# Per-batch split of the key/value set-up in a gated cross-attention and FFN kernel, with tensor-engine warm-up matmuls and weight decoding moved between engines

A Trainium2 kernel in raw Bass, reviewed for correctness before it was run.

## The reference

~~~python
import numpy as np
import jax
import jax.numpy as jnp
def _softmax(x, axis=-1):
    return jax.nn.softmax(x, axis=axis)
def _gelu(x):
    return jax.nn.gelu(x, approximate=True)
def _silu(x):
    return jax.nn.silu(x)
def _sigmoid(x):
    return jax.nn.sigmoid(x)
def _layernorm(x, axis=-1, eps=1e-05):
    m = jnp.mean(x, axis=axis, keepdims=True)
    v = jnp.var(x, axis=axis, keepdims=True)
    return (x - m) / jnp.sqrt(v + eps)
def _scatter_add(tgt, idx, src, axis=0):
    return tgt.at[idx].add(src)
def _segment_sum(src, seg, n):
    return jax.ops.segment_sum(src, seg, n)
kernel_name = 'mk_flamingo_gated_d1_seqx_r4_97c036'
def setup_inputs(seed: int=0):
    np.random.seed(seed)
    _w = jnp.asarray
    def _rec_inputs():
        import jax
        import jax.numpy as jnp
        _rk = jax.random.key(seed)
        x = 7.22e-05 + 1 * jax.random.normal(jax.random.fold_in(_rk, 1), (2, 1024, 256), jnp.float32)
        _lenS = 1024 - jax.random.randint(jax.random.fold_in(_rk, 7), (2,), 0, max(1, 1024 // 4) + 1, jnp.int32)
        _lenS2 = 77 - jax.random.randint(jax.random.fold_in(_rk, 8), (2,), 0, max(1, 77 // 4) + 1, jnp.int32)
        _ctx_1024P = jax.random.normal(jax.random.fold_in(_rk, 11), (2, 16, 256), jnp.float32)
        _ctx_1024c = jax.random.dirichlet(jax.random.fold_in(_rk, 511), 0.3 * jnp.ones((16,), jnp.float32), (2, 77))
        _ctx_1024t = jnp.einsum('bsk,bkd->bsd', _ctx_1024c, _ctx_1024P)
        _ctx_1024t = _ctx_1024t * jax.lax.rsqrt(jnp.mean(jnp.square(_ctx_1024t)) + 1e-12) * 0.953939
        ctx_1024 = 4.13588e-05 + 0.999923 * (_ctx_1024t + 0.3 * jax.random.normal(jax.random.fold_in(_rk, 611), (2, 77, 256), jnp.float32))
        _validS = jnp.arange(1024)[None, :] < _lenS[:, None]
        _validS2 = jnp.arange(77)[None, :] < _lenS2[:, None]
        _causal = jnp.tril(jnp.ones((1024, 1024), dtype=bool))
        mask_BxS2_bk0 = jnp.logical_not(jnp.broadcast_to(_validS2[:, :], (2, 77)))
        _g = jax.random.normal(jax.random.fold_in(_rk, 9001), (2, 1), jnp.float32)
        _g = jnp.sign(_g) * jnp.maximum(jnp.abs(_g), 1.0) + (_g == 0) * 1.0
        g_xattn = _g[0]
        g_ffn = _g[1]
        return (x, ctx_1024, mask_BxS2_bk0, g_xattn, g_ffn)
    x, ctx_1024, mask_BxS2_bk0, g_xattn, g_ffn = _rec_inputs()
    def _L0_xattn_setup():
        import jax, jax.numpy as jnp
        import numpy as np
        B, LQ, LK = (4, 512, 512)
        DQ = DK = DV = DH = 256
        def _xavier(key, shape):
            fan_out, fan_in = shape
            bound = float(np.sqrt(6.0 / (fan_in + fan_out)))
            return jax.random.uniform(key, shape, jnp.float32, -bound, bound)
        key = jax.random.key(seed)
        ks = jax.random.split(key, 6)
        query = jax.random.normal(ks[0], (B, LQ, DQ), jnp.float32)
        k_in = jax.random.normal(ks[1], (B, LK, DK), jnp.float32)
        key_mask = jax.random.randint(ks[2], (B, LK), 0, 2).astype(bool)
        Wk = _xavier(ks[3], (2 * DH, DK))
        bk = jnp.zeros((2 * DH,), jnp.float32)
        Wq = _xavier(ks[4], (DH, DQ))
        bq = jnp.zeros((DH,), jnp.float32)
        Wfc = _xavier(ks[5], (DV, DH))
        bfc = jnp.zeros((DV,), jnp.float32)
        return {'query': query, 'key': k_in, 'key_mask': key_mask, 'Wq': Wq, 'bq': bq, 'Wk': Wk, 'bk': bk, 'Wfc': Wfc, 'bfc': bfc}
    _L0_xattn_all = _L0_xattn_setup()
    _L0_xattn_in = {k: v for k, v in _L0_xattn_all.items() if k in ('Wq', 'bq', 'Wk', 'bk', 'Wfc', 'bfc')}
    del _L0_xattn_all
    def _L0_ffn_setup():
        import jax, jax.numpy as jnp
        import numpy as np
        import math
        D_IN = 256
        FEATURES = (1024, 1024, 256)
        BATCH, SEQ = (8, 512)
        def _conn_dense(kernel_bool, x):
            w = jnp.where(kernel_bool, jnp.float32(1.0), jnp.float32(-1.0))
            return x @ w
        key = jax.random.key(seed)
        kx, kk0, kk1, kk2 = jax.random.split(key, 4)
        x = jax.random.normal(kx, (BATCH, SEQ, D_IN), dtype=jnp.float32)
        k0 = jax.random.randint(kk0, (2 * D_IN, FEATURES[0]), 0, 2).astype(jnp.bool_)
        k1 = jax.random.randint(kk1, (FEATURES[0], FEATURES[1]), 0, 2).astype(jnp.bool_)
        k2 = jax.random.randint(kk2, (FEATURES[1], FEATURES[2]), 0, 2).astype(jnp.bool_)
        s0 = jnp.asarray(1.0 / math.sqrt(2 * D_IN), dtype=jnp.float32)
        s1 = jnp.asarray(1.0 / math.sqrt(FEATURES[0]), dtype=jnp.float32)
        s2 = jnp.asarray(1.0 / math.sqrt(FEATURES[1]), dtype=jnp.float32)
        return {'x': x, 'k0': k0, 'k1': k1, 'k2': k2, 's0': s0, 's1': s1, 's2': s2}
    _L0_ffn_all = _L0_ffn_setup()
    _L0_ffn_in = {k: v for k, v in _L0_ffn_all.items() if k in ('k0', 'k1', 'k2', 's0', 's1', 's2')}
    del _L0_ffn_all
    return {'x': x, 'ctx_1024': ctx_1024, 'mask_BxS2_bk0': mask_BxS2_bk0, 'g_xattn': g_xattn, 'g_ffn': g_ffn, 'L0_xattn_Wq': _L0_xattn_in['Wq'], 'L0_xattn_bq': _L0_xattn_in['bq'], 'L0_xattn_Wk': _L0_xattn_in['Wk'], 'L0_xattn_bk': _L0_xattn_in['bk'], 'L0_xattn_Wfc': _L0_xattn_in['Wfc'], 'L0_xattn_bfc': _L0_xattn_in['bfc'], 'L0_ffn_k0': _L0_ffn_in['k0'], 'L0_ffn_k1': _L0_ffn_in['k1'], 'L0_ffn_k2': _L0_ffn_in['k2'], 'L0_ffn_s0': _L0_ffn_in['s0'], 'L0_ffn_s1': _L0_ffn_in['s1'], 'L0_ffn_s2': _L0_ffn_in['s2']}
def reference(x, ctx_1024, mask_BxS2_bk0, g_xattn, g_ffn, L0_xattn_Wq, L0_xattn_bq, L0_xattn_Wk, L0_xattn_bk, L0_xattn_Wfc, L0_xattn_bfc, L0_ffn_k0, L0_ffn_k1, L0_ffn_k2, L0_ffn_s0, L0_ffn_s1, L0_ffn_s2):
    import jax
    import jax.numpy as jnp
    def _L0_xattn_ref(query, key, key_mask, Wq, bq, Wk, bk, Wfc, bfc):
        import jax, jax.numpy as jnp
        import numpy as np
        B, LQ, LK = (4, 512, 512)
        DQ = DK = DV = DH = 256
        def _xavier(key, shape):
            fan_out, fan_in = shape
            bound = float(np.sqrt(6.0 / (fan_in + fan_out)))
            return jax.random.uniform(key, shape, jnp.float32, -bound, bound)
        bs, timesteps, _ = key.shape
        dim = DH
        q = query @ Wq.T + bq
        c = (key @ Wk.T + bk).reshape(bs, timesteps, 2, dim)
        k = c[:, :, 0]
        v = c[:, :, 1]
        scores = jnp.einsum('bqd,bkd->bqk', q, k)
        scores = jnp.where(key_mask[:, None, :], -jnp.inf, scores)
        attn = jax.nn.softmax(scores, axis=-1)
        out = jnp.einsum('bqk,bkd->bqd', attn, v)
        out = out @ Wfc.T + bfc
        return out
    def _L0_ffn_ref(x, k0, k1, k2, s0, s1, s2):
        import jax, jax.numpy as jnp
        import numpy as np
        import math
        D_IN = 256
        FEATURES = (1024, 1024, 256)
        BATCH, SEQ = (8, 512)
        def _conn_dense(kernel_bool, x):
            w = jnp.where(kernel_bool, jnp.float32(1.0), jnp.float32(-1.0))
            return x @ w
        h = jnp.concatenate([x, -x], axis=-1)
        h = s0 * _conn_dense(k0, h)
        h = jax.nn.relu(h) * 2
        h = s1 * _conn_dense(k1, h)
        h = jax.nn.relu(h) * 2
        h = s2 * _conn_dense(k2, h)
        return h
    x = x + jnp.tanh(g_xattn[0]) * _L0_xattn_ref(_layernorm(x, axis=-1), ctx_1024, mask_BxS2_bk0, L0_xattn_Wq, L0_xattn_bq, L0_xattn_Wk, L0_xattn_bk, L0_xattn_Wfc, L0_xattn_bfc)
    x = x + jnp.tanh(g_ffn[0]) * _L0_ffn_ref(_layernorm(x, axis=-1), L0_ffn_k0, L0_ffn_k1, L0_ffn_k2, L0_ffn_s0, L0_ffn_s1, L0_ffn_s2)
    return x
_drawn_inputs = setup_inputs
def setup_inputs(seed=0):
    import zlib
    import numpy as np
    out = dict(_drawn_inputs(seed))
    spreads = {'L0_xattn_bq': (0.0, 0.1), 'L0_xattn_bk': (0.0, 0.1), 'L0_xattn_bfc': (0.0, 0.1)}
    factors = {}
    for name, (base, spread) in spreads.items():
        noise = np.random.default_rng([zlib.crc32(name.encode()), seed]).standard_normal(out[name].shape)
        drawn = base * np.exp(spread * noise) if base else spread * noise
        out[name] = jnp.asarray(drawn.astype(out[name].dtype))
    for name, factor in factors.items():
        out[name] = (out[name] * factor).astype(out[name].dtype)
    return out
~~~

## The kernel before

This version passed the check below.

~~~python
from contextlib import ExitStack
import numpy as np
import concourse.bass as bass
from concourse import mybir
P = 128
B, S, D, L, H = 2, 1024, 256, 77, 1024
CHUNK = 512
NC = B * S // CHUNK
CB = S // CHUNK
T = CHUNK // P
KD = D // P
KH = H // P
BL = B * L
HB = 2 * KH
TB = 512 // D
HALVES = T // TB
HALF = CHUNK // HALVES
NF = 4
N_SCALE = 2.0 ** 10
W0_SCALE = 2.0 ** -4
W1_SCALE = 2.0 ** -10
OUT_SCALE = 4.0 / (N_SCALE * W0_SCALE * W1_SCALE)
MASKED = -1e30
EPS = 1e-5
RSTD_STEPS = 5
ATTEND_STEPS = 2 * (2 + RSTD_STEPS) + HALVES + 3
def flamingo_kernel(nc, x, xT, ctxT, wkT, wvT, wq, wfcT, bias_cols, bfc, mask, scalars, k0, k1, k2, out):
    f32, f16, u8, i32 = mybir.dt.float32, mybir.dt.float16, mybir.dt.uint8, mybir.dt.int32
    ALU, ACT, AX = mybir.AluOpType, mybir.ActivationFunctionType, mybir.AxisListType
    x_rows = x.rearrange("(c p t) d -> p c t d", c=NC, p=P)
    out_rows = out.rearrange("(c p t) d -> p c t d", c=NC, p=P)
    ctx = ExitStack()
    with ctx:
        def sb(name, shape, dt=f32):
            return ctx.enter_context(nc.sbuf_tensor(name, shape, dt))
        def sem(name):
            return ctx.enter_context(nc.semaphore(name))
        x_sb = sb("x_sb", [P, NC, T, D])
        xT_sb = sb("xT_sb", [P, KD, CHUNK])
        ctxT_sb = sb("ctxT_sb", [P, KD, BL])
        wkT_sb = sb("wkT_sb", [P, KD, D])
        wvT_sb = sb("wvT_sb", [P, KD, D])
        wq_sb = sb("wq_sb", [P, KD, D])
        wfcT_sb = sb("wfcT_sb", [P, KD, D])
        cols = sb("cols", [P, 6])
        bfc_sb = sb("bfc_sb", [L, D])
        mask_sb = sb("mask_sb", [P, BL], u8)
        scal = sb("scal", [P, 5])
        k0_sb = sb("k0_sb", [P, 2 * KD, H], u8)
        k1_sb = sb("k1_sb", [P, KH, H], u8)
        k2_sb = sb("k2_sb", [P, KH, D], u8)
        W0 = sb("W0", [P, KD, H], f16)
        W0_top = sb("W0_top", [P, KD, H], f16)
        W0_bottom = sb("W0_bottom", [P, KD, H], f16)
        W1 = sb("W1", [P, KH, H], f16)
        W2 = sb("W2", [P, KH, D], f16)
        ident = sb("ident", [P, P])
        ones = sb("ones", [P, P])
        wq_mean = sb("wq_mean", [P, 2, KD])
        wqc = sb("wqc", [P, KD, D])
        bq_wide = sb("bq_wide", [P, KD, P])
        KT = sb("KT", [P, KD, BL])
        VT = sb("VT", [P, KD, BL])
        G = sb("G", [P, KD, NC, L])
        key_bias = sb("key_bias", [P, NC, L])
        V2 = sb("V2", [L, NC, D])
        gates = sb("gates", [P, 2])
        gate_x = sb("gate_x", [P, NC])
        all_masked = sb("all_masked", [P, 4, B])
        signs = sb("signs", [P, 3, 2])
        weight_scale = sb("weight_scale", [P, 5])
        out_gate = sb("out_gate", [P, 3])
        stats = sb("stats", [P, T, 6])
        mean_var = sb("mean_var", [P, T, 2])
        var_eps = sb("var_eps", [P, T])
        std = sb("std", [P, T])
        rstd_guess = sb("rstd_guess", [P, T])
        newton = sb("newton", [P, 2, T])
        wait_bearer = sb("wait_bearer", [P, 1])
        rstd_q = sb("rstd_q", [P, T])
        scores = sb("scores", [P, T, L])
        neg_max = sb("neg_max", [P, T])
        probs = sb("probs", [P, T, L])
        prob_sum = sb("prob_sum", [P, T])
        row_scale = sb("row_scale", [P, 2, T])
        rstd_n = sb("rstd_n", [P, T])
        probsT = sb("probsT", [L, CHUNK])
        xn = sb("xn", [P, T, D])
        nT = [sb(f"nT_{h}", [P, KD, CHUNK], f16) for h in ("hi", "lo")]
        h1 = [sb(f"h1_{h}", [P, KH, CHUNK], f16) for h in ("hi", "lo")]
        h2 = [sb(f"h2_{h}", [P, KH, CHUNK], f16) for h in ("hi", "lo")]
        hid = [ctx.enter_context(nc.psum_tensor(f"hid{i}", [P, 512], f32)) for i in range(NF)]
        aux = [ctx.enter_context(nc.psum_tensor(f"aux{i}", [P, 512], f32)) for i in range(4)]
        ps_K, ps_V, ps_G, ps_qb = (h[:, 0:BL * n].rearrange("p (a b) -> p a b", a=n)
                                   for h, n in zip(hid, (KD, KD, KD, 1)))
        ps_V2 = aux[2]
        ps_scores = aux[0][:, 0:T * L].rearrange("p (t l) -> p t l", t=T)
        ps_probsT = [aux[1], aux[0]]
        ps_nT = [aux[h][:, :].rearrange("p (k n) -> p k n", k=KD) for h in range(HALVES)]
        ps_rows = [aux[2 + t // TB][:, (t % TB) * D:(t % TB + 1) * D] for t in range(T)]
        ctx_in, wk_in, wv_in, wq_in, wfc_in = sem("ctx_in"), sem("wk_in"), sem("wv_in"), sem("wq_in"), sem("wfc_in")
        cols_in, scal_in, mask_in, bfc_in = sem("cols_in"), sem("scal_in"), sem("mask_in"), sem("bfc_in")
        x_in = [sem(f"x_in{c}") for c in range(NC)]
        xT_in = sem("xT_in")
        k0_in, k1_in, k2_in = sem("k0_in"), [sem(f"k1_in{i}") for i in range(2)], sem("k2_in")
        ident_step = sem("ident_step")
        ones_set = sem("ones_set")
        setup_step = sem("setup_step")
        wqc_done, bq_wide_done = sem("wqc_done"), sem("bq_wide_done")
        kv_mm = sem("kv_mm")
        key_bias_done = sem("key_bias_done")
        KT_done, VT_done, G_done, V2_done = sem("KT_done"), sem("VT_done"), sem("G_done"), sem("V2_done")
        gates_done, weight_scale_done = sem("gates_done"), sem("weight_scale_done")
        W0_parts_done, W0_done, W1_done, W2_done = (sem("W0_parts_done"), sem("W0_done"),
                                                     sem("W1_done"), sem("W2_done"))
        attend_step = sem("attend_step")
        std_done = sem("std_done")
        scores_mm, neg_max_done, probs_done = sem("scores_mm"), sem("neg_max_done"), sem("probs_done")
        probsT_mm, probsT_done, values_mm = sem("probsT_mm"), sem("probsT_done"), sem("values_mm")
        xn_done, nT_mm, nT_hi_done, nT_lo_done = (sem("xn_done"), sem("nT_mm"), sem("nT_hi_done"),
                                                  sem("nT_lo_done"))
        hidden_mm, hi_done, lo_done = sem("hidden_mm"), sem("hi_done"), sem("lo_done")
        rows_mm, rows_done = sem("rows_mm"), sem("rows_done")
        stored = sem("stored")
        block = ctx.enter_context(nc.Block())
        def at(tensor, c):
            return tensor[:, c] if isinstance(c, int) else tensor[:, bass.ds(c, 1)]
        @block.sync
        def _(sp):
            sp.dma_start(ctxT_sb[:], ctxT).then_inc(ctx_in, 16)
            sp.dma_start(wkT_sb[:], wkT).then_inc(wk_in, 16)
            sp.dma_start(wq_sb[:], wq).then_inc(wq_in, 16)
            sp.dma_start(x_sb[:, 0], x_rows[:, 0]).then_inc(x_in[0], 16)
            sp.dma_start(xT_sb[:], xT[:, 0]).then_inc(xT_in, 16)
            sp.dma_start(wvT_sb[:], wvT).then_inc(wv_in, 16)
            sp.dma_start(wfcT_sb[:], wfcT).then_inc(wfc_in, 16)
            sp.dma_start(k0_sb[:], k0).then_inc(k0_in, 16)
            for i in range(2):
                part = slice(i * KH // 2, (i + 1) * KH // 2)
                sp.dma_start(k1_sb[:, part], k1[:, part]).then_inc(k1_in[i], 16)
            sp.dma_start(k2_sb[:], k2).then_inc(k2_in, 16)
            for c in range(1, NC):
                sp.dma_start(x_sb[:, c], x_rows[:, c]).then_inc(x_in[c], 16)
            with sp.Fori(0, NC - 1) as c:
                sp.wait_ge(scores_mm, c + 1)
                sp.dma_start(xT_sb[:], xT[:, bass.ds(c + 1, 1)]).then_inc(xT_in, 16)
                sp.wait_ge(rows_done, T * c + T)
                sp.dma_start(out_rows[:, bass.ds(c, 1)], x_sb[:, bass.ds(c, 1)]).then_inc(stored, 16)
            for t in range(T):
                sp.wait_ge(rows_done, T * (NC - 1) + t + 1)
                sp.dma_start(out_rows[:, NC - 1, t], x_sb[:, NC - 1, t]).then_inc(stored, 16)
            sp.wait_ge(stored, 16 * (NC - 1 + T))
        @block.gpsimd
        def _(pool):
            pool.dma_start(mask_sb[:], mask.partition_broadcast(P)).then_inc(mask_in, 16)
            pool.dma_start(bfc_sb[:], bfc.partition_broadcast(L)).then_inc(bfc_in, 16)
            nc.gpsimd.memset(ones[:], 1.0).then_inc(ones_set, 1)
            nc.gpsimd.memset(ident[:], 0.0).then_inc(ident_step, 1)
            pool.wait_ge(ident_step, 1)
            nc.gpsimd.affine_select(out=ident[:], in_=ident[:], compare_op=ALU.not_equal, fill=1.0, base=0,
                                    pattern=[[-1, P]], channel_multiplier=1).then_inc(ident_step, 1)
            pool.wait_ge(weight_scale_done, 1)
            pool.wait_ge(k0_in, 16)
            for i, part in enumerate((W0_top, W0_bottom)):
                nc.gpsimd.tensor_scalar(part[:], k0_sb[:, i * KD:(i + 1) * KD], weight_scale[:, i:i + 1], 0.0,
                                        ALU.mult, ALU.add).then_inc(W0_parts_done, 1)
            for k in range(KH):
                if k % (KH // 2) == 0:
                    pool.wait_ge(k1_in[k // (KH // 2)], 16)
                nc.gpsimd.tensor_scalar(W1[:, k], k1_sb[:, k], weight_scale[:, 2:3], weight_scale[:, 3:4],
                                        ALU.mult, ALU.add).then_inc(W1_done, 1)
            pool.wait_ge(k2_in, 16)
            nc.gpsimd.tensor_scalar(W2[:], k2_sb[:], 2.0, -1.0, ALU.mult, ALU.add).then_inc(W2_done, 1)
        @block.scalar
        def _(act):
            act.dma_start(cols[:], bias_cols).then_inc(cols_in, 16)
            act.dma_start(scal[:], scalars.partition_broadcast(P)).then_inc(scal_in, 16)
            act.preload_act_table(ACT.Sqrt)
            def root(c, which):
                act.wait_ge(attend_step, ATTEND_STEPS * c + (3 if which == 0 else ATTEND_STEPS - RSTD_STEPS + 1))
                nc.scalar.activation(std[:], var_eps[:], ACT.Sqrt).then_inc(std_done, 1)
            def exponentials(c):
                for t in range(T):
                    if t % TB == 0:
                        act.wait_ge(neg_max_done, HALVES * c + t // TB + 1)
                    nc.scalar.activation(probs[:, t], scores[:, t], ACT.Exp, bias=neg_max[:, t:t + 1], scale=1.0,
                                         accum_out=prob_sum[:, t:t + 1]).then_inc(probs_done, 1)
            def copy_probsT(c):
                for h in range(HALVES):
                    act.wait_ge(probsT_mm, HALVES * c + h + 1)
                    nc.scalar.activation(probsT[:, h * HALF:(h + 1) * HALF], ps_probsT[h][0:L, 0:HALF],
                                         ACT.Copy).then_inc(probsT_done, 1)
            def split_hi(c):
                for h in range(HALVES):
                    act.wait_ge(nT_mm, HALVES * c + h + 1)
                    nc.scalar.activation(nT[0][:, :, h * HALF:(h + 1) * HALF], ps_nT[h], ACT.Copy,
                                         scale=N_SCALE).then_inc(nT_hi_done, 1)
            def mlp(c, attend_next):
                for n in range(HB):
                    h = (h1, h2)[n // KH][0]
                    act.wait_ge(hidden_mm, HB * c + n + 1)
                    nc.scalar.activation(h[:, n % KH], hid[n % NF][:, :], ACT.Relu).then_inc(hi_done, 1)
                    if attend_next and n == 8:
                        root(c + 1, 0)
                    if attend_next and n == 9:
                        exponentials(c + 1)
                    if attend_next and n == 10:
                        copy_probsT(c + 1)
                    if attend_next and n == 12:
                        root(c + 1, 1)
                    if attend_next and n == 14:
                        split_hi(c + 1)
            act.wait_ge(cols_in, 16)
            act.wait_ge(kv_mm, 1)
            for m in range(KD):
                nc.scalar.activation(KT[:, m], ps_K[:, m], ACT.Identity, bias=cols[:, m:m + 1]).then_inc(KT_done, 1)
            def copy_G(c):
                keys = slice(c // CB * L, (c // CB + 1) * L)
                nc.scalar.activation(G[:, :, c], ps_G[:, :, keys], ACT.Copy).then_inc(G_done, 1)
            act.wait_ge(kv_mm, 2)
            copy_G(0)
            root(0, 0)
            act.preload_act_table(ACT.Exp)
            act.wait_ge(scal_in, 16)
            nc.scalar.activation(gates[:], scal[:, 0:2], ACT.Tanh).then_inc(gates_done, 1)
            act.wait_ge(kv_mm, 4)
            for m in range(KD):
                nc.scalar.activation(VT[:, m], ps_V[:, m], ACT.Identity,
                                     bias=cols[:, KD + m:KD + m + 1]).then_inc(VT_done, 1)
            exponentials(0)
            act.preload_act_table(ACT.Sqrt)
            copy_probsT(0)
            for c in range(1, NC):
                copy_G(c)
            root(0, 1)
            split_hi(0)
            with act.Fori(0, NC - 1) as c:
                mlp(c, True)
            mlp(NC - 1, False)
        @block.vector
        def _(dve):
            V = nc.vector
            def row_rstd(c, base, which, dst):
                V.tensor_scalar(var_eps[:], mean_var[:, :, 1], EPS, None, ALU.add).then_inc(attend_step, 1)
                dve.wait_ge(std_done, 2 * c + which + 1)
                V.reciprocal(rstd_guess[:], std[:]).then_inc(attend_step, 1)
                dve.wait_ge(attend_step, base + 2)
                V.tensor_tensor(newton[:, 0], rstd_guess[:], rstd_guess[:], ALU.mult).then_inc(attend_step, 1)
                dve.wait_ge(attend_step, base + 3)
                V.scalar_tensor_tensor(newton[:, 1], newton[:, 0], -0.5, var_eps[:],
                                       ALU.mult, ALU.mult).then_inc(attend_step, 1)
                dve.wait_ge(attend_step, base + 4)
                V.scalar_tensor_tensor(dst, newton[:, 1], 1.5, rstd_guess[:],
                                       ALU.add, ALU.mult).then_inc(attend_step, 1)
            def tile(c, t):
                return x_sb[:, c, t] if isinstance(c, int) else x_sb[:, bass.ds(c, 1), t]
            def statistics(c, base):
                for t in range(T):
                    last = V.bn_stats(stats[:, t], tile(c, t))
                last.then_inc(attend_step, 1)
                dve.wait_ge(attend_step, base + 1)
                V.tensor_copy(wait_bearer[:], scal[:, 0:1])
                for t in range(T):
                    last = V.bn_aggr(mean_var[:, t], stats[:, t])
                last.then_inc(attend_step, 1)
                dve.wait_ge(attend_step, base + 2)
            def query_rstd(c):
                base = ATTEND_STEPS * c
                statistics(c, base)
                row_rstd(c, base + 2, 0, rstd_q[:])
            def softmax_max(c):
                base = ATTEND_STEPS * c + 2 + RSTD_STEPS
                dve.wait_ge(attend_step, base)
                dve.wait_ge(scores_mm, c + 1)
                for h in range(HALVES):
                    tiles = range(h * TB, (h + 1) * TB)
                    for t in tiles:
                        last = V.scalar_tensor_tensor(scores[:, t], ps_scores[:, t], rstd_q[:, t:t + 1],
                                                      at(key_bias, c), ALU.mult, ALU.add)
                    last.then_inc(attend_step, 1)
                    dve.wait_ge(attend_step, base + h + 1)
                    V.reduce_max(neg_max[:, tiles[0]:tiles[-1] + 1], scores[:, tiles[0]:tiles[-1] + 1], AX.X,
                                 negate=True).then_inc(neg_max_done, 1)
            def residual_and_norm(c):
                base = ATTEND_STEPS * c + 2 + RSTD_STEPS + HALVES
                dve.wait_ge(probs_done, T * c + T)
                V.reciprocal(row_scale[:, 0], prob_sum[:]).then_inc(attend_step, 1)
                dve.wait_ge(attend_step, base + 1)
                V.tensor_scalar(row_scale[:, 1], row_scale[:, 0], gate_x[:, bass.ds(c, 1)], None,
                                ALU.mult).then_inc(attend_step, 1)
                dve.wait_ge(attend_step, base + 2)
                for t in range(T):
                    if t % TB == 0:
                        dve.wait_ge(values_mm, HALVES * c + t // TB + 1)
                    last = V.scalar_tensor_tensor(tile(c, t), ps_rows[t], row_scale[:, 1, t:t + 1], tile(c, t),
                                                  ALU.mult, ALU.add)
                last.then_inc(attend_step, 1)
                dve.wait_ge(attend_step, base + 3)
                V.tensor_copy(wait_bearer[:], scal[:, 0:1])
                statistics(c, base + 3)
                row_rstd(c, base + 5, 1, rstd_n[:])
                dve.wait_ge(attend_step, base + 5 + RSTD_STEPS)
                for t in range(T):
                    V.tensor_scalar(xn[:, t], tile(c, t), mean_var[:, t, 0:1], rstd_n[:, t:t + 1],
                                    ALU.subtract, ALU.mult).then_inc(xn_done, 1)
            def split_lo(c):
                for h in range(HALVES):
                    cols_h = slice(h * HALF, (h + 1) * HALF)
                    dve.wait_ge(nT_hi_done, HALVES * c + h + 1)
                    V.scalar_tensor_tensor(nT[1][:, :, cols_h], ps_nT[h], N_SCALE, nT[0][:, :, cols_h],
                                           ALU.mult, ALU.subtract).then_inc(nT_lo_done, 1)
            def output_rows(c, t, rows):
                V.scalar_tensor_tensor(tile(c, t), rows, out_gate[:, 2:3], tile(c, t),
                                       ALU.mult, ALU.add).then_inc(rows_done, 1)
            def mlp(c, attend_next):
                for n in range(HB):
                    hi, lo = (h1, h2)[n // KH]
                    dve.wait_ge(hi_done, HB * c + n + 1)
                    V.scalar_tensor_tensor(lo[:, n % KH], hid[n % NF][:, :], 0.0, hi[:, n % KH],
                                           ALU.max, ALU.subtract).then_inc(lo_done, 1)
                    if attend_next and n == 8:
                        query_rstd(c + 1)
                        softmax_max(c + 1)
                    if attend_next and n == 11:
                        residual_and_norm(c + 1)
                    if attend_next and n == 14:
                        split_lo(c + 1)
                for t in range(T):
                    if attend_next:
                        if t % TB == 0:
                            dve.wait_ge(rows_mm, HALVES * c + t // TB + 1)
                        output_rows(c, t, ps_rows[t])
                    else:
                        dve.wait_ge(rows_mm, HALVES * (NC - 1) + t + 1)
                        output_rows(c, t, hid[t][:, 0:D])
            dve.wait_ge(scal_in, 16)
            V.tensor_scalar(signs[:, 0], scal[:, 2:4], 0.0, None, ALU.is_lt).then_inc(setup_step, 1)
            dve.wait_ge(setup_step, 1)
            V.scalar_tensor_tensor(signs[:, 1], scal[:, 2:4], 0.0, signs[:, 0],
                                   ALU.is_gt, ALU.subtract).then_inc(setup_step, 1)
            dve.wait_ge(setup_step, 2)
            V.tensor_scalar(weight_scale[:, 0:1], signs[:, 1, 0:1], 2 * W0_SCALE, None, ALU.mult)
            V.tensor_scalar(weight_scale[:, 1:2], signs[:, 1, 0:1], -2 * W0_SCALE, None, ALU.mult)
            V.tensor_scalar(weight_scale[:, 2:3], signs[:, 1, 1:2], 2 * W1_SCALE, None, ALU.mult)
            V.tensor_scalar(weight_scale[:, 3:4], signs[:, 1, 1:2], -W1_SCALE, None,
                            ALU.mult).then_inc(weight_scale_done, 1)
            dve.wait_ge(wq_in, 16)
            V.reduce_sum(wq_mean[:, 0], wq_sb[:], AX.X).then_inc(setup_step, 1)
            dve.wait_ge(setup_step, 3)
            V.tensor_scalar(wq_mean[:, 1], wq_mean[:, 0], -1.0 / D, None, ALU.mult).then_inc(setup_step, 1)
            dve.wait_ge(setup_step, 4)
            for k in range(KD):
                V.tensor_scalar(wqc[:, k], wq_sb[:, k], wq_mean[:, 1, k:k + 1], None,
                                ALU.add).then_inc(wqc_done, 1)
            dve.wait_ge(cols_in, 16)
            dve.wait_ge(ones_set, 1)
            for k in range(KD):
                V.tensor_scalar(bq_wide[:, k], ones[:], cols[:, 2 * KD + k:2 * KD + k + 1], None,
                                ALU.mult).then_inc(bq_wide_done, 1)
            dve.wait_ge(x_in[0], 16)
            query_rstd(0)
            def add_mask(c):
                keys = slice(c // CB * L, (c // CB + 1) * L)
                V.scalar_tensor_tensor(key_bias[:, c], mask_sb[:, keys], MASKED, ps_qb[:, 0, keys],
                                       ALU.mult, ALU.add).then_inc(key_bias_done, 1)
            dve.wait_ge(mask_in, 16)
            dve.wait_ge(kv_mm, 3)
            add_mask(0)
            dve.wait_ge(key_bias_done, 1)
            softmax_max(0)
            for c in range(1, NC):
                add_mask(c)
            V.tensor_tensor(signs[:, 2], signs[:, 1], scal[:, 2:4], ALU.mult).then_inc(setup_step, 1)
            V.tensor_reduce(all_masked[:, 0], mask_sb[:].rearrange("p (b l) -> p b l", b=B), AX.X,
                            ALU.min).then_inc(setup_step, 1)
            dve.wait_ge(setup_step, 6)
            V.scalar_tensor_tensor(out_gate[:, 0:1], signs[:, 2, 0:1], OUT_SCALE, signs[:, 2, 1:2],
                                   ALU.mult, ALU.mult).then_inc(setup_step, 1)
            V.tensor_scalar(all_masked[:, 1], all_masked[:, 0], -1.0, 1.0, ALU.mult, ALU.add).then_inc(setup_step, 1)
            dve.wait_ge(setup_step, 8)
            V.tensor_tensor(out_gate[:, 1:2], out_gate[:, 0:1], scal[:, 4:5], ALU.mult).then_inc(setup_step, 1)
            V.reciprocal(all_masked[:, 2], all_masked[:, 1]).then_inc(setup_step, 1)
            dve.wait_ge(setup_step, 10)
            V.tensor_tensor(all_masked[:, 3], all_masked[:, 2], all_masked[:, 2], ALU.subtract).then_inc(setup_step, 1)
            dve.wait_ge(gates_done, 1)
            V.tensor_tensor(out_gate[:, 2:3], out_gate[:, 1:2], gates[:, 1:2], ALU.mult)
            dve.wait_ge(setup_step, 11)
            for c in range(NC):
                last = V.tensor_tensor(gate_x[:, c:c + 1], all_masked[:, 3, c // CB:c // CB + 1], gates[:, 0:1],
                                       ALU.add)
            last.then_inc(setup_step, 1)
            dve.wait_ge(bfc_in, 16)
            dve.wait_ge(kv_mm, 5)
            for c in range(NC):
                V.tensor_tensor(V2[:, c], ps_V2[0:L, c // CB * D:(c // CB + 1) * D], bfc_sb[:],
                                ALU.add).then_inc(V2_done, 1)
            dve.wait_ge(W0_parts_done, 2)
            V.tensor_tensor(W0[:], W0_top[:], W0_bottom[:], ALU.add).then_inc(W0_done, 1)
            dve.wait_ge(setup_step, 12)
            residual_and_norm(0)
            split_lo(0)
            for c in range(1, NC):
                dve.wait_ge(x_in[c], 16)
            dve.wait_ge(key_bias_done, NC)
            with dve.Fori(0, NC - 1) as c:
                mlp(c, True)
            mlp(NC - 1, False)
        @block.tensor
        def _(pe):
            def query_scores(c):
                pe.wait_ge(xT_in, 16 * c + 16)
                for t in range(T):
                    for k in range(KD):
                        g = G[:, k, c] if isinstance(c, int) else G[:, k, bass.ds(c, 1)]
                        last = nc.tensor.matmul(ps_scores[:, t], xT_sb[:, k, t * P:(t + 1) * P], g,
                                                start=(k == 0), stop=(k == KD - 1))
                last.then_inc(scores_mm, 1)
            def transpose_probs(c):
                for t in range(T):
                    h, i = t // TB, t % TB
                    pe.wait_ge(probs_done, T * c + t + 1)
                    last = nc.tensor.transpose(ps_probsT[h][0:L, i * P:(i + 1) * P], probs[:, t], ident[:])
                    if i == TB - 1:
                        last.then_inc(probsT_mm, 1)
            def attend_values(c):
                for t in range(T):
                    if t % TB == 0:
                        pe.wait_ge(probsT_done, HALVES * c + t // TB + 1)
                    last = nc.tensor.matmul(ps_rows[t][:, :], probsT[:, t * P:(t + 1) * P], at(V2, c),
                                            start=True, stop=True)
                    if t % TB == TB - 1:
                        last.then_inc(values_mm, 1)
            def transpose_xn(c):
                for h in range(HALVES):
                    pe.wait_ge(xn_done, T * c + TB * (h + 1))
                    for k in range(KD):
                        for i in range(TB):
                            last = nc.tensor.transpose(ps_nT[h][:, k, i * P:(i + 1) * P],
                                                       xn[:, h * TB + i, k * P:(k + 1) * P], ident[:])
                    last.then_inc(nT_mm, 1)
            def mlp(c, attend_next):
                for m in range(KH):
                    if m >= NF:
                        pe.wait_ge(lo_done, HB * c + m - NF + 1)
                    for part, ready in enumerate((nT_hi_done, nT_lo_done)):
                        if m == 0:
                            pe.wait_ge(ready, HALVES * c + HALVES)
                        for k in range(KD):
                            last = nc.tensor.matmul(hid[m % NF][:, :], W0[:, k, m * P:(m + 1) * P], nT[part][:, k],
                                                    start=(k == 0 and part == 0), stop=(k == KD - 1 and part == 1))
                    last.then_inc(hidden_mm, 1)
                pe.wait_ge(W1_done, KH)
                for m in range(KH):
                    if attend_next and m == 1:
                        query_scores(c + 1)
                    if attend_next and m == 3:
                        transpose_probs(c + 1)
                    if attend_next and m == 4:
                        attend_values(c + 1)
                    if attend_next and m == 7:
                        transpose_xn(c + 1)
                    pe.wait_ge(lo_done, HB * c + KH + m - NF + 1)
                    for part, ready in enumerate((hi_done, lo_done)):
                        for k in range(KH):
                            if m == 0:
                                pe.wait_ge(ready, HB * c + k + 1)
                            last = nc.tensor.matmul(hid[m % NF][:, :], W1[:, k, m * P:(m + 1) * P], h1[part][:, k],
                                                    start=(k == 0 and part == 0), stop=(k == KH - 1 and part == 1))
                    last.then_inc(hidden_mm, 1)
                pe.wait_ge(W2_done, 1)
                if not attend_next:
                    pe.wait_ge(lo_done, HB * c + HB - NF + 1)
                for t in range(T):
                    rows = ps_rows[t] if attend_next else hid[t][:, 0:D]
                    for part, ready in enumerate((hi_done, lo_done)):
                        for k in range(KH):
                            if t == 0:
                                pe.wait_ge(ready, HB * c + KH + k + 1)
                            last = nc.tensor.matmul(rows, h2[part][:, k, t * P:(t + 1) * P], W2[:, k],
                                                    start=(k == 0 and part == 0), stop=(k == KH - 1 and part == 1))
                    if not attend_next or t % TB == TB - 1:
                        last.then_inc(rows_mm, 1)
            pe.wait_ge(ctx_in, 16)
            pe.wait_ge(wk_in, 16)
            for m in range(KD):
                for k in range(KD):
                    last = nc.tensor.matmul(ps_K[:, m], wkT_sb[:, k, m * P:(m + 1) * P], ctxT_sb[:, k],
                                            start=(k == 0), stop=(k == KD - 1))
            last.then_inc(kv_mm, 1)
            pe.wait_ge(wqc_done, KD)
            pe.wait_ge(KT_done, KD)
            for m in range(KD):
                for k in range(KD):
                    last = nc.tensor.matmul(ps_G[:, m], wqc[:, k, m * P:(m + 1) * P], KT[:, k],
                                            start=(k == 0), stop=(k == KD - 1))
            last.then_inc(kv_mm, 1)
            pe.wait_ge(bq_wide_done, KD)
            for k in range(KD):
                last = nc.tensor.matmul(ps_qb[:, 0], bq_wide[:, k], KT[:, k], start=(k == 0), stop=(k == KD - 1))
            last.then_inc(kv_mm, 1)
            pe.wait_ge(G_done, 1)
            query_scores(0)
            pe.wait_ge(wv_in, 16)
            for m in range(KD):
                for k in range(KD):
                    last = nc.tensor.matmul(ps_V[:, m], wvT_sb[:, k, m * P:(m + 1) * P], ctxT_sb[:, k],
                                            start=(k == 0), stop=(k == KD - 1))
            last.then_inc(kv_mm, 1)
            pe.wait_ge(wfc_in, 16)
            pe.wait_ge(VT_done, KD)
            for b in range(B):
                for k in range(KD):
                    last = nc.tensor.matmul(ps_V2[0:L, b * D:(b + 1) * D], VT[:, k, b * L:(b + 1) * L], wfcT_sb[:, k],
                                            start=(k == 0), stop=(k == KD - 1))
            last.then_inc(kv_mm, 1)
            pe.wait_ge(ident_step, 2)
            transpose_probs(0)
            pe.wait_ge(V2_done, NC)
            attend_values(0)
            transpose_xn(0)
            pe.wait_ge(G_done, NC)
            pe.wait_ge(W0_done, 1)
            with pe.Fori(0, NC - 1) as c:
                mlp(c, True)
            mlp(NC - 1, False)
def kernel(**inputs):
    import concourse.bacc as bacc
    from concourse.bass_utils import run_bass_kernel_spmd
    a = {name: np.asarray(v) for name, v in inputs.items()}
    def tiles(m):
        return np.ascontiguousarray(m.reshape(m.shape[0] // P, P, m.shape[1]).transpose(1, 0, 2))
    x = a["x"].reshape(B * S, D)
    arrays = {
        "x": x,
        "xT": x.reshape(NC, P, T, KD, P).transpose(4, 0, 3, 2, 1).reshape(P, NC, KD, CHUNK),
        "ctxT": tiles(a["ctx_1024"].reshape(BL, D).T),
        "wkT": tiles(a["L0_xattn_Wk"][:D].T),
        "wvT": tiles(a["L0_xattn_Wk"][D:].T),
        "wq": tiles(a["L0_xattn_Wq"]),
        "wfcT": tiles(a["L0_xattn_Wfc"].T),
        "bias_cols": np.concatenate([a["L0_xattn_bk"].reshape(-1, P).T, a["L0_xattn_bq"].reshape(-1, P).T], 1),
        "bfc": a["L0_xattn_bfc"],
        "mask": a["mask_BxS2_bk0"].reshape(BL),
        "scalars": np.concatenate([a[n].reshape(1) for n in
                                   ("g_xattn", "g_ffn", "L0_ffn_s0", "L0_ffn_s1", "L0_ffn_s2")]),
        "k0": tiles(a["L0_ffn_k0"]),
        "k1": tiles(a["L0_ffn_k1"]),
        "k2": tiles(a["L0_ffn_k2"]),
    }
    arrays = {n: np.ascontiguousarray(v) for n, v in arrays.items()}
    nc = bacc.Bacc("TRN2", target_bir_lowering=False, num_devices=1)
    args = [nc.dram_tensor(n, v.shape, mybir.dt.from_np(v.dtype), kind="ExternalInput").ap()
            for n, v in arrays.items()]
    out = nc.dram_tensor("out", (B * S, D), mybir.dt.float32, kind="ExternalOutput").ap()
    flamingo_kernel(nc, *args, out)
    r = run_bass_kernel_spmd(nc, [arrays], core_ids=[0])
    return r.results[0]["out"].reshape(B, S, D)
~~~

## The change

The set-up before the chunk loop is shortened by projecting and folding keys and values for batch 0 first, so chunk 0 can begin attending, and doing batch 1 afterwards while the vector engine finishes chunk 0's residual and norm. One semaphore per product replaces the shared `kv_mm`. Nine matmuls on zeros keep the tensor engine busy while the first loads arrive. The W0 addition moves from the vector engine to GpSimd, and two of the eight W1 row blocks are decoded on the scalar engine.

~~~diff
--- before.py
+++ after.py
@@ -14,16 +14,19 @@
 HB = 2 * KH
 TB = 512 // D
 HALVES = T // TB
 HALF = CHUNK // HALVES
+W1_BY_ACT = 2
+WARM_UP = 9
 NF = 4
 N_SCALE = 2.0 ** 10
 W0_SCALE = 2.0 ** -4
 W1_SCALE = 2.0 ** -10
 OUT_SCALE = 4.0 / (N_SCALE * W0_SCALE * W1_SCALE)
 MASKED = -1e30
 EPS = 1e-5
 RSTD_STEPS = 5
+X1_STEP = 2 + RSTD_STEPS + HALVES + 3
 ATTEND_STEPS = 2 * (2 + RSTD_STEPS) + HALVES + 3
 def flamingo_kernel(nc, x, xT, ctxT, wkT, wvT, wq, wfcT, bias_cols, bfc, mask, scalars, k0, k1, k2, out):
     f32, f16, u8, i32 = mybir.dt.float32, mybir.dt.float16, mybir.dt.uint8, mybir.dt.int32
     ALU, ACT, AX = mybir.AluOpType, mybir.ActivationFunctionType, mybir.AxisListType
@@ -58,10 +61,11 @@
         ones = sb("ones", [P, P])
         wq_mean = sb("wq_mean", [P, 2, KD])
         wqc = sb("wqc", [P, KD, D])
         bq_wide = sb("bq_wide", [P, KD, P])
-        KT = sb("KT", [P, KD, BL])
-        VT = sb("VT", [P, KD, BL])
+        KT = sb("KT", [P, B, KD, L])
+        VT = sb("VT", [P, B, KD, L])
+        warm_up = sb("warm_up", [P, 512], f16)
         G = sb("G", [P, KD, NC, L])
         key_bias = sb("key_bias", [P, NC, L])
         V2 = sb("V2", [L, NC, D])
         gates = sb("gates", [P, 2])
@@ -90,11 +94,10 @@
         h1 = [sb(f"h1_{h}", [P, KH, CHUNK], f16) for h in ("hi", "lo")]
         h2 = [sb(f"h2_{h}", [P, KH, CHUNK], f16) for h in ("hi", "lo")]
         hid = [ctx.enter_context(nc.psum_tensor(f"hid{i}", [P, 512], f32)) for i in range(NF)]
         aux = [ctx.enter_context(nc.psum_tensor(f"aux{i}", [P, 512], f32)) for i in range(4)]
-        ps_K, ps_V, ps_G, ps_qb = (h[:, 0:BL * n].rearrange("p (a b) -> p a b", a=n)
-                                   for h, n in zip(hid, (KD, KD, KD, 1)))
-        ps_V2 = aux[2]
+        ps_K, ps_V, ps_G = (h[:, 0:L * KD].rearrange("p (a b) -> p a b", a=KD) for h in hid[0:3])
+        ps_qb, ps_V2 = hid[3][:, 0:L], aux[2][0:L, 0:D]
         ps_scores = aux[0][:, 0:T * L].rearrange("p (t l) -> p t l", t=T)
         ps_probsT = [aux[1], aux[0]]
         ps_nT = [aux[h][:, :].rearrange("p (k n) -> p k n", k=KD) for h in range(HALVES)]
         ps_rows = [aux[2 + t // TB][:, (t % TB) * D:(t % TB + 1) * D] for t in range(T)]
@@ -103,15 +106,16 @@
         x_in = [sem(f"x_in{c}") for c in range(NC)]
         xT_in = sem("xT_in")
         k0_in, k1_in, k2_in = sem("k0_in"), [sem(f"k1_in{i}") for i in range(2)], sem("k2_in")
         ident_step = sem("ident_step")
-        ones_set = sem("ones_set")
+        ones_set, warm_up_set = sem("ones_set"), sem("warm_up_set")
         setup_step = sem("setup_step")
         wqc_done, bq_wide_done = sem("wqc_done"), sem("bq_wide_done")
-        kv_mm = sem("kv_mm")
+        K_mm, G_mm, qb_mm, V_mm, V2_mm = sem("K_mm"), sem("G_mm"), sem("qb_mm"), sem("V_mm"), sem("V2_mm")
         key_bias_done = sem("key_bias_done")
         KT_done, VT_done, G_done, V2_done = sem("KT_done"), sem("VT_done"), sem("G_done"), sem("V2_done")
         gates_done, weight_scale_done = sem("gates_done"), sem("weight_scale_done")
+        W1_by_act_done = sem("W1_by_act_done")
         W0_parts_done, W0_done, W1_done, W2_done = (sem("W0_parts_done"), sem("W0_done"),
                                                      sem("W1_done"), sem("W2_done"))
         attend_step = sem("attend_step")
         std_done = sem("std_done")
@@ -126,11 +130,11 @@
         def at(tensor, c):
             return tensor[:, c] if isinstance(c, int) else tensor[:, bass.ds(c, 1)]
         @block.sync
         def _(sp):
+            sp.dma_start(wq_sb[:], wq).then_inc(wq_in, 16)
             sp.dma_start(ctxT_sb[:], ctxT).then_inc(ctx_in, 16)
             sp.dma_start(wkT_sb[:], wkT).then_inc(wk_in, 16)
-            sp.dma_start(wq_sb[:], wq).then_inc(wq_in, 16)
             sp.dma_start(x_sb[:, 0], x_rows[:, 0]).then_inc(x_in[0], 16)
             sp.dma_start(xT_sb[:], xT[:, 0]).then_inc(xT_in, 16)
             sp.dma_start(wvT_sb[:], wvT).then_inc(wv_in, 16)
             sp.dma_start(wfcT_sb[:], wfcT).then_inc(wfc_in, 16)
@@ -151,8 +155,9 @@
                 sp.dma_start(out_rows[:, NC - 1, t], x_sb[:, NC - 1, t]).then_inc(stored, 16)
             sp.wait_ge(stored, 16 * (NC - 1 + T))
         @block.gpsimd
         def _(pool):
+            nc.gpsimd.memset(warm_up[:], 0.0).then_inc(warm_up_set, 1)
             pool.dma_start(mask_sb[:], mask.partition_broadcast(P)).then_inc(mask_in, 16)
             pool.dma_start(bfc_sb[:], bfc.partition_broadcast(L)).then_inc(bfc_in, 16)
             nc.gpsimd.memset(ones[:], 1.0).then_inc(ones_set, 1)
             nc.gpsimd.memset(ident[:], 0.0).then_inc(ident_step, 1)
@@ -163,10 +168,12 @@
             pool.wait_ge(k0_in, 16)
             for i, part in enumerate((W0_top, W0_bottom)):
                 nc.gpsimd.tensor_scalar(part[:], k0_sb[:, i * KD:(i + 1) * KD], weight_scale[:, i:i + 1], 0.0,
                                         ALU.mult, ALU.add).then_inc(W0_parts_done, 1)
-            for k in range(KH):
-                if k % (KH // 2) == 0:
+            pool.wait_ge(W0_parts_done, 2)
+            nc.gpsimd.tensor_tensor(W0[:], W0_top[:], W0_bottom[:], ALU.add).then_inc(W0_done, 1)
+            for k in range(W1_BY_ACT, KH):
+                if k in (W1_BY_ACT, KH // 2):
                     pool.wait_ge(k1_in[k // (KH // 2)], 16)
                 nc.gpsimd.tensor_scalar(W1[:, k], k1_sb[:, k], weight_scale[:, 2:3], weight_scale[:, 3:4],
                                         ALU.mult, ALU.add).then_inc(W1_done, 1)
             pool.wait_ge(k2_in, 16)
@@ -209,32 +216,43 @@
                     if attend_next and n == 12:
                         root(c + 1, 1)
                     if attend_next and n == 14:
                         split_hi(c + 1)
+            def evacuate_K(b):
+                act.wait_ge(K_mm, b + 1)
+                for m in range(KD):
+                    nc.scalar.activation(KT[:, b, m], ps_K[:, m], ACT.Identity,
+                                         bias=cols[:, m:m + 1]).then_inc(KT_done, 1)
+            def evacuate_G(b):
+                act.wait_ge(G_mm, b + 1)
+                for c in range(b * CB, (b + 1) * CB):
+                    nc.scalar.activation(G[:, :, c], ps_G, ACT.Copy).then_inc(G_done, 1)
+            def evacuate_V(b):
+                act.wait_ge(V_mm, b + 1)
+                for m in range(KD):
+                    nc.scalar.activation(VT[:, b, m], ps_V[:, m], ACT.Identity,
+                                         bias=cols[:, KD + m:KD + m + 1]).then_inc(VT_done, 1)
             act.wait_ge(cols_in, 16)
-            act.wait_ge(kv_mm, 1)
-            for m in range(KD):
-                nc.scalar.activation(KT[:, m], ps_K[:, m], ACT.Identity, bias=cols[:, m:m + 1]).then_inc(KT_done, 1)
-            def copy_G(c):
-                keys = slice(c // CB * L, (c // CB + 1) * L)
-                nc.scalar.activation(G[:, :, c], ps_G[:, :, keys], ACT.Copy).then_inc(G_done, 1)
-            act.wait_ge(kv_mm, 2)
-            copy_G(0)
+            evacuate_K(0)
+            evacuate_G(0)
             root(0, 0)
             act.preload_act_table(ACT.Exp)
+            evacuate_V(0)
+            exponentials(0)
             act.wait_ge(scal_in, 16)
             nc.scalar.activation(gates[:], scal[:, 0:2], ACT.Tanh).then_inc(gates_done, 1)
-            act.wait_ge(kv_mm, 4)
-            for m in range(KD):
-                nc.scalar.activation(VT[:, m], ps_V[:, m], ACT.Identity,
-                                     bias=cols[:, KD + m:KD + m + 1]).then_inc(VT_done, 1)
-            exponentials(0)
+            copy_probsT(0)
             act.preload_act_table(ACT.Sqrt)
-            copy_probsT(0)
-            for c in range(1, NC):
-                copy_G(c)
+            evacuate_K(1)
+            evacuate_V(1)
+            evacuate_G(1)
             root(0, 1)
             split_hi(0)
+            act.wait_ge(weight_scale_done, 1)
+            act.wait_ge(k1_in[0], 16)
+            for k in range(W1_BY_ACT):
+                nc.scalar.activation(W1[:, k], k1_sb[:, k], ACT.Identity, bias=weight_scale[:, 3:4],
+                                     scale=weight_scale[:, 2:3]).then_inc(W1_by_act_done, 1)
             with act.Fori(0, NC - 1) as c:
                 mlp(c, True)
             mlp(NC - 1, False)
         @block.vector
@@ -358,19 +376,23 @@
                 V.tensor_scalar(bq_wide[:, k], ones[:], cols[:, 2 * KD + k:2 * KD + k + 1], None,
                                 ALU.mult).then_inc(bq_wide_done, 1)
             dve.wait_ge(x_in[0], 16)
             query_rstd(0)
-            def add_mask(c):
-                keys = slice(c // CB * L, (c // CB + 1) * L)
-                V.scalar_tensor_tensor(key_bias[:, c], mask_sb[:, keys], MASKED, ps_qb[:, 0, keys],
-                                       ALU.mult, ALU.add).then_inc(key_bias_done, 1)
+            def add_mask(b):
+                dve.wait_ge(qb_mm, b + 1)
+                for c in range(b * CB, (b + 1) * CB):
+                    V.scalar_tensor_tensor(key_bias[:, c], mask_sb[:, b * L:(b + 1) * L], MASKED, ps_qb,
+                                           ALU.mult, ALU.add).then_inc(key_bias_done, 1)
+            def evacuate_V2(b):
+                dve.wait_ge(V2_mm, b + 1)
+                for c in range(b * CB, (b + 1) * CB):
+                    V.tensor_tensor(V2[:, c], ps_V2, bfc_sb[:], ALU.add).then_inc(V2_done, 1)
             dve.wait_ge(mask_in, 16)
-            dve.wait_ge(kv_mm, 3)
             add_mask(0)
-            dve.wait_ge(key_bias_done, 1)
+            dve.wait_ge(key_bias_done, CB)
             softmax_max(0)
-            for c in range(1, NC):
-                add_mask(c)
+            dve.wait_ge(bfc_in, 16)
+            evacuate_V2(0)
             V.tensor_tensor(signs[:, 2], signs[:, 1], scal[:, 2:4], ALU.mult).then_inc(setup_step, 1)
             V.tensor_reduce(all_masked[:, 0], mask_sb[:].rearrange("p (b l) -> p b l", b=B), AX.X,
                             ALU.min).then_inc(setup_step, 1)
             dve.wait_ge(setup_step, 6)
@@ -388,17 +410,12 @@
             for c in range(NC):
                 last = V.tensor_tensor(gate_x[:, c:c + 1], all_masked[:, 3, c // CB:c // CB + 1], gates[:, 0:1],
                                        ALU.add)
             last.then_inc(setup_step, 1)
-            dve.wait_ge(bfc_in, 16)
-            dve.wait_ge(kv_mm, 5)
-            for c in range(NC):
-                V.tensor_tensor(V2[:, c], ps_V2[0:L, c // CB * D:(c // CB + 1) * D], bfc_sb[:],
-                                ALU.add).then_inc(V2_done, 1)
-            dve.wait_ge(W0_parts_done, 2)
-            V.tensor_tensor(W0[:], W0_top[:], W0_bottom[:], ALU.add).then_inc(W0_done, 1)
             dve.wait_ge(setup_step, 12)
             residual_and_norm(0)
+            add_mask(1)
+            evacuate_V2(1)
             split_lo(0)
             for c in range(1, NC):
                 dve.wait_ge(x_in[c], 16)
             dve.wait_ge(key_bias_done, NC)
@@ -448,9 +465,10 @@
                         for k in range(KD):
                             last = nc.tensor.matmul(hid[m % NF][:, :], W0[:, k, m * P:(m + 1) * P], nT[part][:, k],
                                                     start=(k == 0 and part == 0), stop=(k == KD - 1 and part == 1))
                     last.then_inc(hidden_mm, 1)
-                pe.wait_ge(W1_done, KH)
+                pe.wait_ge(W1_by_act_done, W1_BY_ACT)
+                pe.wait_ge(W1_done, KH - W1_BY_ACT)
                 for m in range(KH):
                     if attend_next and m == 1:
                         query_scores(c + 1)
                     if attend_next and m == 3:
@@ -479,46 +497,60 @@
                             last = nc.tensor.matmul(rows, h2[part][:, k, t * P:(t + 1) * P], W2[:, k],
                                                     start=(k == 0 and part == 0), stop=(k == KH - 1 and part == 1))
                     if not attend_next or t % TB == TB - 1:
                         last.then_inc(rows_mm, 1)
+            def product(dst, lhsT, rhs):
+                for k in range(KD):
+                    last = nc.tensor.matmul(dst, lhsT(k), rhs(k), start=(k == 0), stop=(k == KD - 1))
+                return last
+            def project_K(b):
+                for m in range(KD):
+                    last = product(ps_K[:, m], lambda k: wkT_sb[:, k, m * P:(m + 1) * P],
+                                   lambda k: ctxT_sb[:, k, b * L:(b + 1) * L])
+                last.then_inc(K_mm, 1)
+            def project_V(b):
+                for m in range(KD):
+                    last = product(ps_V[:, m], lambda k: wvT_sb[:, k, m * P:(m + 1) * P],
+                                   lambda k: ctxT_sb[:, k, b * L:(b + 1) * L])
+                last.then_inc(V_mm, 1)
+            def fold_keys(b):
+                pe.wait_ge(KT_done, KD * (b + 1))
+                for m in range(KD):
+                    last = product(ps_G[:, m], lambda k: wqc[:, k, m * P:(m + 1) * P], lambda k: KT[:, b, k])
+                last.then_inc(G_mm, 1)
+                product(ps_qb, lambda k: bq_wide[:, k], lambda k: KT[:, b, k]).then_inc(qb_mm, 1)
+            def fold_values(b):
+                pe.wait_ge(VT_done, KD * (b + 1))
+                product(ps_V2, lambda k: VT[:, b, k], lambda k: wfcT_sb[:, k]).then_inc(V2_mm, 1)
+            pe.wait_ge(warm_up_set, 1)
+            for _ in range(WARM_UP):
+                nc.tensor.matmul(hid[3][:, :], warm_up[:, 0:P], warm_up[:], start=True, stop=True)
             pe.wait_ge(ctx_in, 16)
             pe.wait_ge(wk_in, 16)
-            for m in range(KD):
-                for k in range(KD):
-                    last = nc.tensor.matmul(ps_K[:, m], wkT_sb[:, k, m * P:(m + 1) * P], ctxT_sb[:, k],
-                                            start=(k == 0), stop=(k == KD - 1))
-            last.then_inc(kv_mm, 1)
+            project_K(0)
             pe.wait_ge(wqc_done, KD)
-            pe.wait_ge(KT_done, KD)
-            for m in range(KD):
-                for k in range(KD):
-                    last = nc.tensor.matmul(ps_G[:, m], wqc[:, k, m * P:(m + 1) * P], KT[:, k],
-                                            start=(k == 0), stop=(k == KD - 1))
-            last.then_inc(kv_mm, 1)
             pe.wait_ge(bq_wide_done, KD)
-            for k in range(KD):
-                last = nc.tensor.matmul(ps_qb[:, 0], bq_wide[:, k], KT[:, k], start=(k == 0), stop=(k == KD - 1))
-            last.then_inc(kv_mm, 1)
+            fold_keys(0)
             pe.wait_ge(G_done, 1)
             query_scores(0)
             pe.wait_ge(wv_in, 16)
-            for m in range(KD):
-                for k in range(KD):
-                    last = nc.tensor.matmul(ps_V[:, m], wvT_sb[:, k, m * P:(m + 1) * P], ctxT_sb[:, k],
-                                            start=(k == 0), stop=(k == KD - 1))
-            last.then_inc(kv_mm, 1)
+            project_V(0)
             pe.wait_ge(wfc_in, 16)
-            pe.wait_ge(VT_done, KD)
-            for b in range(B):
-                for k in range(KD):
-                    last = nc.tensor.matmul(ps_V2[0:L, b * D:(b + 1) * D], VT[:, k, b * L:(b + 1) * L], wfcT_sb[:, k],
-                                            start=(k == 0), stop=(k == KD - 1))
-            last.then_inc(kv_mm, 1)
+            fold_values(0)
             pe.wait_ge(ident_step, 2)
             transpose_probs(0)
+            pe.wait_ge(V2_done, CB)
+            attend_values(0)
+            project_K(1)
+            project_V(1)
+            pe.wait_ge(G_done, CB)
+            pe.wait_ge(key_bias_done, CB)
+            fold_keys(1)
+            pe.wait_ge(attend_step, X1_STEP)
+            fold_values(1)
+            transpose_xn(0)
+            pe.wait_ge(key_bias_done, NC)
             pe.wait_ge(V2_done, NC)
-            attend_values(0)
-            transpose_xn(0)
             pe.wait_ge(G_done, NC)
             pe.wait_ge(W0_done, 1)
             with pe.Fori(0, NC - 1) as c:
                 mlp(c, True)
~~~

## The check

The check is the build for the chip, then a run in the instruction-level simulator with its race detector on. The run must end, and the outputs must be finite and agree with the reference within bounds. The ways it can end:

A. it passes
B. a data race: two accesses to the same memory (SBUF, PSUM or DRAM) that nothing orders, a PSUM bank conflict among them
C. a semaphore race: a wait that different increments can meet, or an increment or clear that is not ordered with a wait and can change what the wait sees
D. deadlock or hang: instructions wait on each other for ever, whether the build finds the cycle, the simulator stops, or the run times out
E. NaN or inf turns up in an output or on the way
F. wrong values: finite, but they differ from the reference by more than the check allows
G. a read of memory that was never written or still holds another tile's data, or an access out of bounds
H. the build refuses the kernel: no space, an operand or instruction that the hardware rules do not allow, or a check of the builder such as low-precision accumulation
I. the chip stops the program with an error

## The review, before the run

The highest risk is PSUM reuse, because five regions are now written twice before the loop.

- `hid[0]` (`ps_K`): `project_K(1)` follows `fold_keys(0)`, which waited `KT_done` 2, so ScalarE has finished reading. The loop's first write to it follows `KT_done` 4 in `fold_keys(1)`.
- `hid[1]` (`ps_V`): `fold_values(0)` waits `VT_done` 2 before `project_V(1)`. `fold_values(1)` waits 4 before the loop.
- `hid[2]` (`ps_G`): two copies per batch give `G_done` 2, then 4. `pe.wait_ge(G_done, CB)` guards the second fold and `pe.wait_ge(G_done, NC)` guards the loop. `query_scores(0)` needs only `G[:, k, 0]`, so its wait for 1 is enough.
- `hid[3]` (`ps_qb`): the warm-up writes come from the same engine and are overwritten with `start=True`. `key_bias_done` CB guards `fold_keys(1)`, and NC guards the loop.
- `aux[2]` (`ps_V2`, shared with `ps_rows[0]` and `ps_rows[1]`): this place deserves the least trust. `V2_done` CB precedes `attend_values(0)`. Then `fold_values(1)` overwrites rows that VectorE reads for the residual, guarded by `pe.wait_ge(attend_step, X1_STEP)`.
  - The count for chunk 0 is statistics 2, rstd 7, two softmax halves 9, reciprocal 10, row scale 11, last residual row 12.
  - X1_STEP = 2+5+2+3 = 12, so it matches.
  - The loop's reuse follows `V2_done` NC.

Under the Trainium skill's PSUM page, a starting matmul clears written-bits over the whole bank. All groups here run one after another within a bank, so no open sum is lost.

Deadlock, engine by engine:
- ScalarE runs K0, G0, root, V0, exponentials, tanh, probsT copy, K1, V1, G1, root(0,1).
- VectorE's `evacuate_V2(0)` needs `V2_mm` 1. That needs V0 evacuated, which comes before the exponentials.
- `gates_done` now follows `exponentials(0)`, whose maxima VectorE has already posted.
- `root(0, 1)` sits behind `evacuate_G(1)`. At the second fold, before it posts `G_mm` 2, the tensor engine waits for `G_done` 2, `key_bias_done` 2 and `KT_done` 4, all available earlier.
- `fold_values(1)` needs step 12, which comes before `root(0, 1)` is needed at step 15.
- `add_mask(1)` and `evacuate_V2(1)` come after `xn_done`, so `transpose_xn(0)` is not held by them. No cycle remains.

Counts: GpSimd posts `W1_done` 6 times for k = 2..7, against a wait of KH − W1_BY_ACT = 6. ScalarE posts `W1_by_act_done` 2 against a wait of 2. The k1 waits fall at k = 2 and k = 4, on `k1_in[0]` and `k1_in[1]`. Each new semaphore has one incrementing engine, so no wait can be met by a different producer.

W0 on GpSimd: the Trainium skill's GPSIMD page says consecutive Pool instructions are no barrier between cores. `pool.wait_ge(W0_parts_done, 2)` orders the addition, and the tensor engine waits `W0_done`. VectorE no longer touches W0.

W1 on ScalarE: it waits `weight_scale_done` and `k1_in[0]`. It computes scale·k + bias, giving ±2^-10 exactly in fp16. The Trainium skill's page on ScalarE activation LUTs allows per-partition pointer scale and bias, and puts identity in every table set. The uint8 input is new to this engine in this kernel, a small build risk.

Shapes: `KT[:, b, k]` is [128, 77], matching `ps_G[:, m]` and `ps_qb`. `VT[:, b, k]` as stationary gives 77 output rows, matching `aux[2][0:L, 0:D]`. The lambdas are called inside `product` at once, so `m` is current. `key_bias` and `V2` chunks 0 and 1 take batch 0, and chunks 2 and 3 take batch 1.

Uninitialised reads: `warm_up` is memset before `warm_up_set`. Space: 1 KiB more SBUF per partition, no more PSUM, about 59 semaphores.

Numerics are unchanged: the products are the same with fewer columns, and the masking and gate code is only reordered.

Chances: A 89, B 3, C 1, D 2, E 0.5, F 1, G 0.5, H 2.5, I 0.5.

Forecast: A

## The result

The version passed the check.

## Why

The version passed, and the code shows why. Each PSUM buffer of the key/value set-up is now filled once per batch, and each second fill sits behind a wait that covers the readers of the first.

**`aux[2]`, shared by `ps_V2`, `ps_rows[0]` and `ps_rows[1]`.**
- `pe.wait_ge(V2_done, CB)` stands before `attend_values(0)`, so VectorE has copied batch 0's product out.
- `attend_values(0)` then fills the rows, and VectorE reads them in `residual_and_norm(0)`.
- `pe.wait_ge(attend_step, X1_STEP)` holds `fold_values(1)` until the last residual row posts. The count is 2 for statistics, 7 after the rstd steps, 9 after the softmax halves, then 10, 11 and 12. X1_STEP is 2+5+2+3 = 12.
- A wait of 11 would be met before any residual row had posted. The matmul would then be unordered with VectorE's read of the same bank.
- A wait above 19 could not be met before the loop, because chunk 0 posts only 19 steps.

**Order on VectorE.** `residual_and_norm(0)` stands before `evacuate_V2(1)`. Had they been exchanged, `evacuate_V2(1)` would wait for the second `V2_mm`. On the tensor engine that post stands behind the wait for step 12, which `residual_and_norm(0)` posts later in VectorE's code. Both engines would stop.

**Order on ScalarE.** `evacuate_K(1)`, `evacuate_V(1)`, `evacuate_G(1)` match the tensor engine's `project_K(1)`, `project_V(1)`, `fold_keys(1)`. With `evacuate_G(1)` first, ScalarE would wait for the second `G_mm`. On the tensor engine that post stands behind `KT_done` 4, which ScalarE's later `evacuate_K(1)` supplies.

**The `hid` banks.**
- `hid[0]`: the `KT_done` waits in `fold_keys` (2, then 4) cover the second fill and the loop's first write.
- `hid[1]`: the `VT_done` waits in `fold_values` do the same.
- `hid[2]`: `pe.wait_ge(G_done, CB)` guards the second fill and `pe.wait_ge(G_done, NC)` guards the loop.
- `hid[3]`: `pe.wait_ge(key_bias_done, CB)`, then `NC`. The `NC` wait names the last readers of `ps_qb` ahead of the loop's first four hidden blocks, which carry no `lo_done` wait; `V2_done` NC, posted later in VectorE's code, is also waited for before the loop. The warm-up results there have no reader, and `ps_qb` opens with `start=True`.

**Moved weights.**
- W0: `pool.wait_ge(W0_parts_done, 2)` orders the addition, and the tensor engine waits for `W0_done`.
- W1: GpSimd decodes k = 2 to 7, six posts against `KH - W1_BY_ACT` = 6. ScalarE decodes two blocks into its own semaphore against a wait of 2. Had the old `pe.wait_ge(W1_done, KH)` stayed, it would have waited for eight posts out of six.
- Values: scale·k + bias gives the same ±2^-10, exact in fp16, as on GpSimd.

**Not settled.** The slips above were not run. The pass does not show which waits are strictly needed, nor whether the set-up became shorter.

## On a chip

By the code, every matmul accumulation group opens with `start=True` and every cross-engine reuse of a bank has a semaphore wait, so these sums should not depend on written-bits left by an earlier kernel; the printed code shows no flag for the transposes. No run shown tells whether the nine matmuls on zeros raise the tensor engine's clock on a chip, or how ScalarE's uint8-to-fp16 Identity decode behaves there.

## The review in hindsight

The forecast was right. The deciding step was counting `attend_step` for chunk 0 up to 12 and matching it to X1_STEP, at the place the review trusted least. Walking ScalarE, the tensor engine and VectorE in code order then closed the deadlock question.

One argument is loose. For the W0 addition the review cites the rule that consecutive Pool instructions are no barrier between cores. That hazard concerns partitions another core wrote. Here the two decodes and the addition all cover the same 128 partitions elementwise, so each core reads back what it wrote itself. The wait still orders the accesses, so the conclusion stands.

The small build risk it kept for a uint8 input on ScalarE did not materialise: the build accepted it.

## What to carry to other kernels

When one bulk set-up step is split into per-batch passes over the same PSUM banks, check that each second fill waits for every reader of the first, including readers that know the bank under another name. Where the guard is a step count, add the steps up one by one to the exact reader. Then compare the order of the new passes on each engine, since an evacuation placed ahead of what its producer waits for closes a cycle. When work is divided between two engines, recount the posts on each side against the changed waits.
